# A change to a kernel

A Trainium2 kernel in raw Bass. Each change is traced through the code before it is run; then its result is given, and at the end why.

## The inputs

The reference program's inputs, by name, type and shape:

~~~text
L0_attn_x: float32 [4, 512, 128]
L0_attn_ln_g: float32 [128]
L0_attn_ln_b: float32 [128]
L0_attn_mh_g: float32 [8, 64]
L0_attn_mh_b: float32 [8, 64]
L0_attn_W_up_l: float32 [256, 128]
L0_attn_b_up_l: float32 [256]
L0_attn_W_up_r: float32 [512, 128]
L0_attn_b_up_r: float32 [512]
L0_attn_W_down: float32 [128, 512]
L0_attn_b_down: float32 [128]
L0_attn_conv_w: float32 [4]
L0_attn_conv_b: float32 []
L0_attn_W_skip: float32 [512, 256]
L0_attn_b_skip: float32 [512]
L0_attn_W_i: float32 [8, 256]
L0_attn_b_i: float32 [8]
L0_attn_W_f: float32 [8, 256]
L0_attn_b_f: float32 [8]
L0_attn_W_o: float32 [512, 256]
L0_attn_b_o: float32 [512]
L0_attn_W_q: float32 [512, 256]
L0_attn_b_q: float32 [512]
L0_attn_W_k: float32 [512, 256]
L0_attn_b_k: float32 [512]
L0_attn_W_v: float32 [512, 256]
L0_attn_b_v: float32 [512]
L0_ffn_w_router: float32 [128, 8]
L0_ffn_w1: float32 [8, 128, 512]
L0_ffn_b1: float32 [8, 512]
L0_ffn_w2: float32 [8, 512, 128]
L0_ffn_b2: float32 [8, 128]
~~~

## The kernel

This version passes the check below. Parts that the changes do not touch are left out, as marked.

~~~python
import math
from contextlib import ExitStack
import concourse.bass as bass
from concourse import mybir
F32 = mybir.dt.float32
F32R = mybir.dt.float32r
BF16 = mybir.dt.bfloat16
I32 = mybir.dt.int32
U32 = mybir.dt.uint32
ALU = mybir.AluOpType
ACT = mybir.ActivationFunctionType
AX_X = mybir.AxisListType.X
P = 128
D = 128
NT = 16
NB = 4
NC = 4
S = NC * P
NE = 8
# ... lines 20 to 23 left out
SLOT = D + 1
RING = 4
H = 8
HD = 64
HID = H * HD
# ... lines 29 to 35 stand in the diff
CAP = 15.0
NEG = -1.0e30
CONST = {}
_at = 0
for _n, _w in (("ident", 128), ("tri", 128), ("ones", 128), ("fill", 23), ("token", 16), ("rev", 8), ("thr", 16),
# ... lines 41 to 52 left out
class Steps:
    def __init__(self, eng, sem):
        self.eng, self.sem, self.base, self.n = eng, sem, 0, 0
# ... lines 56 to 58 left out
    def do(self, ins):
        self.did(ins)
        self.eng.wait_ge(self.sem, self.base + self.n)
    def settle(self):
        self.eng.wait_ge(self.sem, self.base + self.n)
    def loop(self, i, per):
        self.before = self.base + self.n
# ... lines 66 to 69 left out
def macaron(nc, x, consts, colpack, rowpack, w_router, w1, w2, b2, wul, wult, wurt, wqt, wkt, wskt, wvt, wot,
# ... lines 71 to 73 left out
    NFILL = -(-NSLOT // FROWS)
# ... lines 75 to 77 left out
    with ExitStack() as ctx:
        def sb(name, shape, dt=F32):
            return ctx.enter_context(nc.sbuf_tensor(name, shape, dt))
        def sem(name):
            return ctx.enter_context(nc.semaphore(name))
        bank = [ctx.enter_context(nc.psum_tensor(f"bank{i}", [P, 512], F32)) for i in range(8)]
        with ExitStack() as first:
            def whole(name, shape):
                return first.enter_context(nc.sbuf_tensor(name, shape, F32))
# ... lines 87 to 94 left out
        with ExitStack() as second:
            second.enter_context(nc.sbuf_tensor("BEFORE_XN1", [P, NE * FC * D + 4 * HID], F32))
            XN1 = second.enter_context(nc.sbuf_tensor("XN1", [P, NT, SLOT], F32))
# ... lines 98 to 104 left out
        X = sb("X", [P, NT, D])
# ... lines 106 to 108 left out
        W1 = sb("W1", [P, NE, W1C])
        B2 = sb("B2", [P, NE, D])
# ... lines 111 to 127 left out
        def const(name):
            a, w = CONST[name]
            return K[:, a:a + w]
# ... lines 131 to 138 left out
        XN = [XN0, XN1]
# ... lines 140 to 146 left out
        INCL = sb("INCL", [P, NE, NT])
        RK = sb("RK", [P, NT, NE])
# ... lines 149 to 152 left out
        EID, ROWNO = sb("EID", [P, 24], I32), sb("ROWNO", [P, 24], I32)
# ... lines 154 to 161 left out
        XBT = sb("XBT", [P, 2, P])
        W1R = sb("W1R", [P, 2, W1C])
# ... lines 164 to 214 left out
        OUT = sb("OUT", [P, HID])
        B2R = OUT[:, :].rearrange("p (j d) -> p j d", j=RING)
# ... lines 217 to 226 left out
        slots_filled = [sem(f"slots_filled_{f}") for f in range(2)]
        dve_step, pool_step = sem("dve_step"), sem("pool_step")
# ... lines 229 to 232 left out
        var_ready, rstd_ready, xn_ready = per_ffn("var_ready"), per_ffn("rstd_ready"), per_ffn("xn_ready")
# ... lines 234 to 236 left out
        ranks_full, pos_ready, scattered = per_ffn("ranks_full"), per_ffn("pos_ready"), per_ffn("scattered")
        scattered_early, roots_ready = sem("scattered_early"), sem("roots_ready")
        eid_ready, xb_loaded = per_ffn("eid_ready"), per_ffn_ring("xb_loaded")
        xbt_full, xbt_copied, w1_copied = per_ffn("xbt_full"), per_ffn("xbt_copied"), per_ffn("w1_copied")
# ... lines 241 to 251 left out
        pj_full, pj_free = sem("pj_full"), [sem(f"pj_free_{i}") for i in range(2)]
# ... lines 253 to 259 left out
        PJ = bank[0:2]
        TR, DM = bank[2], bank[3]
        SB = bank[4:6]
        NB_ = bank[6:8]
        EARLY_LOGITS, EARLY_RANKS = PJ[1], PJ[0]
        LATE_LOGITS, LATE_RANKS = bank[6], bank[7]
# ... lines 266 to 282 stand in the diff
            return dm_full, b * NDM + DM_USES.index(use) + 1
        def dm_read_at(b, use):
            return dm_free, b * NDM + DM_USES.index(use) + 2
        def tr_at(b, use):
            return b * NTR + TR_USES.index(use) + 1
        def tr_read_at(b, use):
            return tr_free, tr_at(b, use) + 1
# ... lines 290 to 298 stand in the diff
                for j in range(RING):
                    turn(RING * n + j, j, n)
            for j in range(NBLK % RING):
                turn(NBLK // RING * RING + j, j, NBLK // RING)
        GROUPS = [[(0, NT // 2), (NT // 2, NT)], [(0, NT - 4), (NT - 4, NT)]]
        TAIL = NBLK // RING * RING
        @block.sync
        def _(sp):
# ... lines 307 to 309 left out
            sp.dma_start(slots[0].rearrange("(p k) w -> p k w", p=P), FILL).then_inc(slots_filled[0], 16)
# ... lines 311 to 314 left out
            sp.dma_start(W1[:, :, :], w1).then_inc(ffn_loaded, 16)
            sp.dma_start(W2[:, :, :, :], w2).then_inc(ffn_loaded, 16)
            sp.dma_start(B2[:, :, :], b2.partition_broadcast(P)).then_inc(ffn_loaded, 16)
            for f in range(2):
                if f == 1:
                    for i in range(NFILL):
                        rows = slots[1][i * FROWS * P:(i + 1) * FROWS * P, :]
                        sp.dma_start(rows.rearrange("(p k) w -> p k w", p=P), FILL1[:, :, :]).then_inc(slots_filled[1], 16)
                    sp.wait_ge(*pj_full_at(NB - 1, "s3"))
# ... lines 324 to 330 left out
                def turn(k, j, n):
                    if isinstance(k, int) and k + RING >= NBLK:
                        return
                    sp.wait_ge(xbt_full[f], k + 1)
                    sp.wait_ge(idx_copied[f], k + 1)
                    if f == 1 and j == AHEAD - RING:
                        sp.wait_ge(eid_ready[f], 2)
                        sp.wait_ge(scattered[f], 16 * (NT - EARLY))
# ... lines 339 to 341 left out
                else:
                    sp.wait_ge(eid_ready[f], 1)
                first = [row_of(j) for j in range(RING)]
                if f == 1:
                    sp.wait_ge(scattered_early, 16 * EARLY)
# ... lines 347 to 353 left out
                for j in range(RING):
                    sp.wait_ge(y_sent[f][j], 16 * len(range(j, NBLK, RING)))
# ... lines 356 to 363 left out
        def _(pool):
            g = nc.gpsimd
            step = Steps(pool, pool_step)
# ... lines 367 to 376 left out
            step.settle()
            count(144, [[1, NC], [0, H]], 0, 0).then_inc(counted, 1)
            step.did(g.memset(FILL, 0.0))
            step.did(g.memset(FILL1[:, :, 0:D], 0.0))
            step.did(g.memset(FILL1[:, :, D:SLOT], 1.0e6))
            step.settle()
            def rstd(f, group):
# ... lines 384 to 391 stand in the diff
                                         in_=XN[f][:, t, :], in_offset=None).then_inc(done, 16)
            def ffn(f):
                if f == 0:
                    pool.wait_ge(first_loaded, 32)
                    g.tensor_copy(FILL[:, :, D], const("fill")).then_inc(fill_made, 1)
# ... lines 397 to 401 left out
                    pool.wait_ge(slots_filled[0], 16)
                    pool.wait_ge(pos_ready[0], 1)
                    pool.wait_ge(xn_ready[0], NT)
                    scatter(0, 0, NT, scattered[0])
                else:
                    pool.wait_ge(pos_ready[1], 2)
                    pool.wait_ge(xn_ready[1], NT)
# ... lines 409 to 419 left out
            def add_bdown(b):
                pool.wait_ge(u_ready, b + 1)
                g.tensor_tensor(UB[:, :, :], UB[:, :, :],
                                row("bdown", D).unsqueeze(1).to_broadcast([P, 4, D]), ALU.add).then_inc(ubd_ready, 1)
            def roots(b, c):
                pool.wait_ge(hvar_ready, b * NC + c + 1)
                g.tensor_tensor(HS[:, 3, :], HS[:, 2, :], MHALF[:, 0:H], ALU.pow).then_inc(roots_ready, 1)
            def head_norm(b, c):
# ... lines 428 to 432 left out
                step.do(g.tensor_tensor(H2[:, :, :], H2[:, :, :],
                                        row("mhg", HID).rearrange("p (h d) -> p h d", h=H), ALU.mult))
                pool.wait_ge(*pj_read_at(b, f"s{c}"))
                g.tensor_tensor(H2[:, :, :].rearrange("p h d -> p (h d)"), H2[:, :, :].rearrange("p h d -> p (h d)"),
                                SK[c], ALU.add).then_inc(hn_ready, 1)
            def sequence(b, last):
                if not last:
# ... lines 440 to 462 stand in the diff
            add_bdown(0)
            with pool.Fori(0, NB - 1) as b:
                step.loop(b, 3 * (NC - 1))
                sequence(b, False)
            step.looped(NB - 1)
            sequence(NB - 1, True)
            ffn(1)
        @block.scalar
        def _(act):
# ... lines 472 to 477 left out
            def xn_channels(f, q):
                if f == 0:
                    act.wait_ge(xt_full[f], q + 1)
                    done = xt_copied[f]
                elif q < 3:
                    act.wait_ge(*pj_full_at(NB - 1, f"xt{q}"))
                    done = pj_free[q % 2]
                else:
# ... lines 486 to 504 stand in the diff
                    for dst, src in ((WQT[:, :, :], wqt), (WKT[:, :, :], wkt), (WSKT[:, :, :], wskt),
                                     (WDT[:, :, :], wdt)):
                        act.dma_start(dst, src).then_inc(attn_loaded, 16)
                    act.wait_ge(consts_loaded, 16)
                    a.activation(IDB[:, :], ident, ACT.Copy)
                    a.activation(TRIB[:, :], const("tri"), ACT.Copy)
                    a.activation(ONESB[:, :], const("ones"), ACT.Copy)
                    a.activation(MASKB[:, :], const("mask"), ACT.Copy)
                    act.wait_ge(picks_ready, 1)
                    a.activation(SELQ[:, :, :].rearrange("p c (h s) -> p (c h) s", h=H),
                                 PICK[:, :, :].rearrange("p c h -> p (c h)").unsqueeze(2).to_broadcast([P, NC * H, P]),
                                 ACT.Copy).then_inc(constants_cast, 1)
                    act.wait_ge(fold_full, 2)
                    a.activation(WCH[:, :], bank[5][:, 0:256], ACT.Copy).then_inc(w_high, 1)
                    act.wait_ge(fold_full, 4)
# ... lines 520 to 528 stand in the diff
                        ins = a.activation(HT[:, j % 2, c, :], bank[2 + j % 2][:, c * P:(c + 1) * P], ACT.Relu,
                                           bias=W1R[:, j % 2, F + c:F + c + 1])
# ... lines 531 to 541 stand in the diff
                    exponentials(1)
            def head_in(b):
                act.wait_ge(*pj_full_at(b, "z"))
                a.activation(XTH[:, :], PJ[0][:, :], ACT.Copy).then_inc(xt_high, 1)
            def head_silu(b):
# ... lines 547 to 553 stand in the diff
                act.wait_ge(*pj_read_at(b, "x1"))
                a.activation(TH, YH, ACT.Tanh).then_inc(tanh_ready, 1)
            def round_xc(b):
                act.wait_ge(xc_ready, b + 2)
# ... lines 558 to 571 stand in the diff
                cols = DM[:, 0:2 * P].rearrange("p (i c r) -> p i c r", i=2, c=NC)
                per_chunk = DM[:, 2 * P:2 * P + 2 * NC * NP_].rearrange("p (i c m) -> p i c m", i=2, c=NC)
                a.activation(AC[:, :, :], cols[:, 0, :, 0:H], ACT.Copy)
                a.activation(EW[:, :, :], cols[:, 1, :, 0:H], ACT.Exp)
                a.activation(MINB[:, :, :], per_chunk[:, 1], ACT.Copy)
                a.activation(DEC[:, :, :], per_chunk[:, 0], ACT.Exp).then_inc(dm_free, 1)
# ... lines 578 to 584 stand in the diff
                elif what == "o":
                    a.activation(OT[:, c % 2, :], PJ[i][:, :], ACT.Tanh, scale=0.5).then_inc(pj_free[i], 1)
                elif what == "r":
                    a.activation(RTH[:, :], PJ[i][:, :], ACT.Tanh, scale=0.5).then_inc(rth_ready, 1)
                else:
                    a.activation(SK[c], PJ[i][:, :], ACT.Copy).then_inc(pj_free[i], 1)
            def decays(b, c, hf):
                n = b * NC + c
                act.wait_ge(pt_ready, 2 * n + 1)
                act.wait_ge(*dm_full_at(b, f"{('even', 'odd')[hf]}{c}"))
                for m in range(4):
                    h = 2 * m + hf
                    ins = a.activation(DT[:, hf, m, :], DM[:, m * P:(m + 1) * P], ACT.Exp, bias=AC[:, c, h:h + 1])
                ins.then_inc(dm_free, 1)
# ... lines 599 to 608 left out
            def out_t(b, c):
                act.wait_ge(*tr_full_at(b, f"o{c}"))
                a.activation(OUTT[:, :, :].rearrange("p m t -> p (m t)"), TR[:, :], ACT.Copy, scale=0.5)\
                    .then_inc(tr_free, 1)
            def chunk(b, c, last):
                nxt = (b, c + 1) if c < NC - 1 else None if last else (b + 1, 0)
                if c:
# ... lines 616 to 626 stand in the diff
                    take(*nxt, "o")
                state_decays(b, c)
                if c == NC - 1 and not last:
                    round_xc(b + 1)
                    head_gates(b + 1)
                if nxt:
# ... lines 633 to 643 stand in the diff
            def sequence(b, last):
                for c in range(NC):
# ... lines 646 to 662 left out
            def split_weights():
# ... lines 664 to 666 left out
                for high, weights, scale in ((WQH, WQT, 1.0), (WKH, WKT, HD ** -0.5), (WSKH, WSKT, 1.0)):
                    a.activation(high[:, :, :], weights[:, :, :], ACT.Copy, scale=scale).then_inc(w_high, 1)
# ... lines 669 to 687 left out
        def _(pe):
# ... lines 689 to 695 left out
            def xn_channels(f, q):
                if f == 0:
                    pe.wait_ge(x_loaded[q], 16)
# ... lines 699 to 705 stand in the diff
                    pe.wait_ge(xt_copied[f], q - 1)
                for j in range(4):
                    ins = t_.transpose(bank[q % 2][:, j * P:(j + 1) * P], X[:, 4 * q + j, :], ident)
                ins.then_inc(pj_full if f == 1 and q < 3 else xt_full[f], 1)
            def logits(f, q):
                if f == 0:
                    dst = bank[3]
                    pe.wait_ge(xt_copied[f], q + 1)
                    pe.wait_ge(router_ready, 1)
                else:
                    dst = LATE_LOGITS
                    pe.wait_ge(xt_copied[f], 1)
                    pe.wait_ge(hv_read, NB * NC + 1)
                for t in range(4 * q, 4 * q + 4):
                    ins = mm(dst[:, t * NE:(t + 1) * NE], XNT[:, q, t % 4 * P:(t % 4 + 1) * P], WRC[:, :])
                ins.then_inc(logits_full[f], 1)
            def early_logits(q):
                pe.wait_ge(*pj_read_at(NB - 1, f"xt{q}"))
                dst = pj_wait(NB - 1, "lg")
                for t in range(4 * q, 4 * q + 4):
                    ins = mm(dst[:, t * NE:(t + 1) * NE], XNT[:, q, t % 4 * P:(t % 4 + 1) * P], WRC[:, :])
                if q == 2:
                    ins.then_inc(pj_full, 1)
            def early_ranks():
                pe.wait_ge(onehot_ready[1], 1)
                pj_wait(NB - 1, "rk")
                oh = OH[:, 0:EARLY, :].rearrange("p t e -> p (t e)")
                n = EARLY * NE
                mm(EARLY_RANKS[:, 0:n], const("tri"), oh)
                mm(EARLY_RANKS[:, n:2 * n], const("ones"), oh).then_inc(pj_full, 1)
            def late_ranks():
                pe.wait_ge(onehot_ready[1], 2)
                pe.wait_ge(constants_cast, 1)
                n = NT - EARLY
                oh = OHB[:, :, :].rearrange("p t e -> p (t e)")
                mm(LATE_RANKS[:, 0:n * NE], TRIB[:, :], oh, True, False)
                for i in range(1, n):
                    mm(LATE_RANKS[:, i * NE:n * NE], ONESB[:, :], oh[:, 0:(n - i) * NE], False, i == n - 1)
                for i in range(n):
                    ins = mm(LATE_RANKS[:, n * NE:(n + 1) * NE], ONESB[:, :], oh[:, i * NE:(i + 1) * NE], i == 0, i == n - 1)
                ins.then_inc(ranks_full[1], 1)
            def ffn(f):
                if f == 0:
                    pe.wait_ge(first_loaded, 32)
                    mm(bank[3][:, 2 * P:2 * P + NE], const("ones"), WR[:, :]).then_inc(router_sum, 1)
                for q in range(3 * f, 4):
                    xn_channels(f, q)
# ... lines 753 to 761 stand in the diff
                    mm(bank[2][:, P:2 * P], const("ones"), oh).then_inc(ranks_full[f], 1)
# ... lines 763 to 765 left out
                    for j in range(2):
                        ins = mm(bank[4][:, j * D:(j + 1) * D], WULT[:, 3 + j * P:3 + (j + 1) * P], TZ[:, :])
# ... lines 768 to 771 left out
                    mm(bank[6][:, :], ident[0:1, :], row("br", HID)[0:1, :], False, True).then_inc(fold_full, 1)
                    pe.wait_ge(folds_ready, 3)
                    for i, w, bias in ((7, WVT, "bv"), (4, WOT, "bo")):
                        for j in range(2):
                            mm(bank[i][:, :], FOLD[:, j, :], w[:, j, :], j == 0, False)
                        mm(bank[i][:, :], ident[0:1, :], row(bias, HID)[0:1, :], False, True).then_inc(fold_full, 1)
# ... lines 778 to 786 left out
                pe.wait_ge(eid_ready[f], 1)
                def turn_x(k, j, n):
                    pe.wait_ge(xb_loaded[f][j], 16 * (n + 1))
                    t_.transpose(bank[j % 2][:, 0:P], XB[:, j, 0:D], ident).then_inc(xbt_full[f], 1)
                def up(k, j):
                    pe.wait_ge(xbt_copied[f], k + 1)
                    pe.wait_ge(w1_copied[f], k + 1)
# ... lines 794 to 798 left out
                def down(k, j, e):
# ... lines 800 to 803 left out
                    for c in range(FC):
                        ins = mm(bank[6 + j % 2][:, 0:D], HT[:, j % 2, c, :], W2[:, e, c, :], c == 0, c == FC - 1)
                    ins.then_inc(y_full[f], 1)
                def turn(k, j, n):
                    e = pe.value_load(EID[0:1, bass.ds(k, 1)], min_val=0, max_val=NE - 1)
                    if not (isinstance(k, int) and k + 2 >= NBLK):
                        turn_x(k + 2, (j + 2) % RING, n + (j + 2) // RING)
# ... lines 811 to 818 stand in the diff
                u = pj_uses(b).index(use)
                pe.wait_ge(pj_free[u % 2], b * (NPJ // 2) + u // 2 + 1)
                return PJ[u % 2]
            def dm_wait(b, use):
                pe.wait_ge(dm_free, b * NDM + DM_USES.index(use) + 1)
                return DM
            def tr_wait(b, use):
                pe.wait_ge(tr_free, tr_at(b, use))
# ... lines 827 to 833 left out
            def head_x(b):
                pe.wait_ge(*pj_read_at(b, "z"))
# ... lines 836 to 839 left out
            def head_gates(b):
                pe.wait_ge(xc_ready, b + 2)
                dst = pj_wait(b, "gates")
# ... lines 843 to 876 left out
            def project(b, c, what):
# ... lines 878 to 883 left out
                dst = pj_wait(b, f"{what}{c}")
# ... lines 885 to 889 left out
            def decays(b, c, hf):
                dm_wait(b, f"{('even', 'odd')[hf]}{c}")
                mm(DM[:, :], IDB[:, :], MASKB[:, :], True, False)
                for m in range(4):
                    h = 2 * m + hf
                    ins = mm(DM[:, m * P:(m + 1) * P], SELQ[:, c, h * P:(h + 1) * P], M3[:, :], False, m == 3)
                ins.then_inc(dm_full, 1)
# ... lines 897 to 901 left out
            def scores(b, c):
                if c == 0:
                    pe.wait_ge(*pj_read_at(b, "k2"))
                    pe.wait_ge(*pj_read_at(b, "k3"))
# ... lines 906 to 912 left out
            def from_state(b, c):
# ... lines 914 to 916 left out
                else:
                    pe.wait_ge(*tr_read_at(b, f"u{c - 1}"))
# ... lines 919 to 924 left out
            def to_state(b, c):
                pe.wait_ge(*pj_read_at(b, f"v{c}"))
                pe.wait_ge(*tr_read_at(b, f"k{c}"))
# ... lines 928 to 932 left out
            def values(b, c):
                pe.wait_ge(*pj_read_at(b, f"v{c}"))
# ... lines 935 to 951 left out
            def chunk(b, c, last):
                more = c < NC - 1
                nxt = (b, c + 1) if more else None if last else (b + 1, 0)
                if c:
                    decays(b, c, 0)
                    scores(b, c)
                else:
# ... lines 959 to 971 stand in the diff
                if nxt:
                    project(*nxt, "o")
                if more:
                    k_tokens(b, c + 1)
# ... lines 976 to 1001 stand in the diff
                head_columns(b)
                if between:
                    between()
                pe.wait_ge(m3_ready, b + 1)
                decays(b, 0, 0)
# ... lines 1007 to 1038 left out
        def _(dve):
            v = nc.vector
            step = Steps(dve, dve_step)
# ... lines 1042 to 1059 left out
            def layer_moments(f, group):
                lo, hi = GROUPS[f][group]
                for t in range(lo, hi):
                    if f == 0 and t % 4 == 0:
                        dve.wait_ge(x_loaded[t // 4], 16)
                    did(v.bn_stats(ST[:, t, :], X[:, t, :]))
                step.settle()
                moments(ST[:, lo:hi, :], LNA[:, :, lo:hi], D)
                v.tensor_scalar(LNA[:, 4, lo:hi], LNA[:, 3, lo:hi], 1e-5, None, ALU.add).then_inc(var_ready[f], 1)
# ... lines 1069 to 1072 left out
            def shift(f, group):
                lo, hi = GROUPS[f][group]
                dve.wait_ge(rstd_ready[f], group + 1)
# ... lines 1076 to 1108 left out
            def below_top(lo, hi, logits):
                return v.tensor_tensor(EX[:, lo:hi, :], logits, bc(RT[:, 0, lo:hi], [P, hi - lo, NE]), ALU.subtract)
            def scale_logits(f):
                v.tensor_tensor(EX[:, :, :], EX[:, :, :], bc(LNA[:, 5, :], [P, NT, NE]), ALU.mult).then_inc(shifted[f], 1)
            def early_choice():
# ... lines 1114 to 1120 stand in the diff
                did(v.tensor_scalar(CT[:, 0, :], const("rev"), -float(REGION * P), float(NE * REGION * P), ALU.mult, ALU.add))
                do(v.tensor_copy(TOTE[:, :, 0:EARLY], EARLY_RANKS[:, n:2 * n].rearrange("p (t e) -> p e t", e=NE)))
                do(v.tensor_tensor_scan(INCL[:, :, :].rearrange("p e t -> p (e t)"), const("reset16"),
                                        TOTE[:, :, :].rearrange("p e t -> p (e t)"), 0.0, ALU.mult, ALU.add))
                do(v.tensor_copy(CT[:, 1, :], INCL[:, :, EARLY - 1]))
            def early_route():
# ... lines 1127 to 1134 stand in the diff
            def early_blocks():
                do(v.tensor_tensor(CMP[:, :, :], bc(CT[:, 1, :], [P, NE, NT]),
                                   const("thr").unsqueeze(1).to_broadcast([P, NE, NT]), ALU.is_ge))
                do(v.tensor_reduce(CT[:, 2, :], CMP[:, :, :], AX_X, ALU.add))
                do(v.tensor_scalar(CT[:, 2, :], CT[:, 2, :], -1.0, None, ALU.add))
                do(v.tensor_tensor_scan(CT[:, 3, :], const("ones")[:, 0:NE], CT[:, 2, :], 0.0, ALU.mult, ALU.add))
                did(v.tensor_tensor(CT[:, 4, :], CT[:, 2, :], CT[:, 3, :], ALU.subtract))
                did(v.tensor_scalar(CT[:, 9, :], CT[:, 2, :], -1.0, float(REGION), ALU.mult, ALU.add))
                step.settle()
                do(v.tensor_scalar(CT[:, 4, :], CT[:, 4, :], float(AHEAD), 0.0, ALU.add, ALU.max))
                do(v.tensor_tensor(CT[:, 4, :], CT[:, 4, :], CT[:, 2, :], ALU.min))
                table(0, AHEAD, CT[:, 3, :])
                numbers(0, AHEAD)
            def numbers(at, n):
                did(v.tensor_scalar(ROWNO[:, at:at + n], ROWF[:, at:at + n], float(P), None, ALU.mult))
                do(v.tensor_scalar(EIDF[:, at:at + n], EIDF[:, at:at + n], float(NE - 1), None, ALU.min))
                v.tensor_copy(EID[:, at:at + n], EIDF[:, at:at + n]).then_inc(eid_ready[1], 1)
                dve.wait_ge(eid_ready[1], 2 if at else 1)
# ... lines 1153 to 1161 left out
            def late_route():
                n = NT - EARLY
                lgt = LATE_LOGITS[:, EARLY * NE:NT * NE].rearrange("p (t e) -> p t e", e=NE)
# ... lines 1165 to 1168 left out
                did(below_top(EARLY, NT, lgt))
                step.settle()
                dve.wait_ge(ranks_full[1], 1)
                do(v.tensor_tensor(RK[:, EARLY:NT, :], LATE_RANKS[:, 0:n * NE].rearrange("p (t e) -> p t e", e=NE),
                                   CT[:, 10, :].unsqueeze(1).to_broadcast([P, n, NE]), ALU.add))
                do(v.tensor_tensor(RK[:, EARLY:NT, :], RK[:, EARLY:NT, :], OHB[:, :, :], ALU.mult))
# ... lines 1175 to 1181 stand in the diff
                did(v.tensor_tensor(CT[:, 7, :], CT[:, 6, :], CT[:, 4, :], ALU.subtract))
                did(v.tensor_scalar(CT[:, 9, :], CT[:, 6, :], -1.0, float(REGION), ALU.mult, ALU.add))
# ... lines 1184 to 1189 stand in the diff
            def first_route():
                f = 0
                logits = bank[3][:, 0:NT * NE].rearrange("p (t e) -> p t e", e=NE)
# ... lines 1193 to 1211 left out
                v.tensor_copy(POS[:, :], RT[:, 4, :]).then_inc(pos_ready[f], 1)
# ... lines 1213 to 1219 left out
                v.tensor_copy(EID[:, :], EIDF[:, :]).then_inc(eid_ready[f], 1)
                dve.wait_ge(eid_ready[f], 1)
            def blocks(f):
                def copy_idx(k, j):
                    dve.wait_ge(xbt_full[f], k + 1)
                    if not (isinstance(k, int) and k < RING):
                        dve.wait_ge(y_sent[f][j], 4 * (k - j))
                    if f == 0:
                        v.tensor_copy(IDX[:, j:j + 1], XB[:, j, D:D + 1]).then_inc(idx_copied[f], 1)
# ... lines 1229 to 1232 left out
                def copy_w1(k, j):
                    e = dve.value_load(EID[0:1, bass.ds(k, 1)], min_val=0, max_val=NE - 1)
                    if not (isinstance(k, int) and k < 2):
                        dve.wait_ge(relu_act[f], k - 1)
                        dve.wait_ge(relu_dve[f], k - 1)
                    v.tensor_copy(B2R[:, j, :], B2[:, e, :])
                    v.tensor_copy(W1R[:, j % 2, :], W1[:, e, :]).then_inc(w1_copied[f], 1)
# ... lines 1240 to 1245 left out
                def add_b2(k, j):
                    dve.wait_ge(y_full[f], k + 1)
                    v.tensor_tensor(YB[:, j, :], bank[6 + j % 2][:, 0:D], B2R[:, j, :], ALU.add).then_inc(y_ready[f], 1)
                def turn(k, j, n):
                    def within(i):
                        return not (isinstance(k, int) and k + i >= NBLK)
                    if within(1):
                        relu(k + 1, (j + 1) % RING)
                        copy_idx(k + 1, (j + 1) % RING)
# ... lines 1255 to 1268 stand in the diff
                    scale_logits(1)
                    shares(1)
# ... lines 1271 to 1377 left out
            def scale_norm(b):
                dve.wait_ge(a_rstd, b + 1)
                v.tensor_tensor(ZB[:, :, 1:], UB[:, :, 1:], bc(LA[:, 7, :], [P, 4, D - 1]), ALU.mult).then_inc(z_ready, 1)
                dve.wait_ge(z_ready, b + 1)
                v.tensor_tensor(UB[:, :, :], UB[:, :, :], bc(LA[:, 6, :], [P, 4, D]), ALU.mult).then_inc(u_ready, 1)
# ... lines 1383 to 1396 left out
            def low_xt(b):
                dve.wait_ge(xt_high, b + 1)
                v.tensor_tensor(XTL[:, :], PJ[0][:, :], XTH[:, :].bitcast(F32), ALU.subtract).then_inc(pj_free[0], 1)
            def low_xc(b):
                dve.wait_ge(xc_high, b + 1)
                dve.wait_ge(*pj_full_at(b, "gates"))
# ... lines 1403 to 1410 left out
            def gate_scans(b):
                dve.wait_ge(*pj_read_at(b, "gates"))
# ... lines 1413 to 1440 left out
            def take_k(b, c):
                if c == 0:
                    dve.wait_ge(*dm_read_at(b, "columns"))
                dve.wait_ge(*tr_full_at(b, f"k{c}"))
                v.tensor_tensor(KW[:, c % 2, :, :], TR[:, :].rearrange("p (h d) -> p h d", h=H),
# ... lines 1446 to 1452 stand in the diff
                n = b * NC + c
                dve.wait_ge(st_full, 2 * n + hf + 1)
                dve.wait_ge(*dm_read_at(b, f"{('even', 'odd')[hf]}{c}"))
                v.tensor_tensor(PT[:, hf, :, :].rearrange("p m t -> p (m t)"), SB[hf][:, :],
                                DT[:, hf, :, :].rearrange("p m t -> p (m t)"), ALU.mult).then_inc(pt_ready, 1)
# ... lines 1458 to 1461 left out
            def new_state(b, c):
# ... lines 1463 to 1468 left out
                dve.wait_ge(*tr_read_at(b, f"u{c}"))
            def centre(b, c):
# ... lines 1471 to 1483 left out
                dve.wait_ge(*pj_read_at(b, f"o{c}"))
# ... lines 1485 to 1495 left out
            def norm_products(b, c):
                dve.wait_ge(roots_ready, b + c - 2 if c == 3 and not (isinstance(b, int) and b == NB - 1) else b + c - 1)
# ... lines 1498 to 1500 left out
                dve.wait_ge(*pj_read_at(b, f"s{c}"))
                v.tensor_tensor(flat, flat, SK[c], ALU.add).then_inc(hn_ready, 1)
            def gate(b, c):
                dve.wait_ge(hn_ready, b * NC + c + 2)
                dve.wait_ge(*pj_read_at(b, f"r{c}"))
# ... lines 1506 to 1509 left out
            def update_x(b, c):
                dve.wait_ge(*tr_full_at(b, f"d{c}"))
                t = X[:, bass.ds(b * 4 + c, 1), :].rearrange("p a d -> p (a d)")
# ... lines 1513 to 1518 stand in the diff
                    take_k(b, 0)
                if c >= 2:
# ... lines 1521 to 1532 stand in the diff
                    gate_scans(b + 1)
                    take_r(b + 1, 0)
# ... lines 1535 to 1543 stand in the diff
                    scale_norm(b + 1)
                if more:
# ... lines 1546 to 1553 left out
            def sequence(b, last):
                for c in range(NC):
                    chunk(b, c, last)
# ... lines 1557 to 1577 stand in the diff
            reset_state()
# ... lines 1579 to 1591 left out
            dve.wait_ge(*tr_read_at(NB - 1, "d3"))
# ... lines 1593 to 1615 left out
def kernel(**inputs):
# ... lines 1617 to 1635 left out
    gates = np.zeros((P, 2, 40), np.float32)
# ... lines 1637 to 1655 left out
~~~

## The check

Each version is built for the chip and then run in the instruction-level simulator with its race detector on. The run must end, and the outputs must be finite and agree with the reference within bounds. A version can fail by a data race, a semaphore race, a deadlock, NaN or inf, wrong values, a read of memory that it has not written, or a refusal by the build. The simulator fills memory that was never written with NaN and refuses most reads of bytes that still belong to an earlier tile.

## Change 1, to the kernel above

~~~diff
--- before.py
+++ after.py
@@ -29,7 +29,7 @@
 NP_ = H // 2
 EARLY = NT - 4
 AHEAD = 5
-AMID = 7
+AMID, AMORE = 4, 9
 REGION = NT
 NSLOT = NE * REGION + NBLK - AHEAD
 FROWS = 4
@@ -266,17 +266,17 @@
         PJ_USES = ["z", "x0", "x1", "v0", "o0", "gates", "r0", "q0", "q1", "q2", "q3", "k0", "k1", "k2", "k3", "s0",
                    *(f"{what}{c}" for c in range(1, NC) for what in "vors")]
         NPJ = len(PJ_USES)
-        LAST_USES = [*PJ_USES, "xt0", "xt1", "xt2", "lg", "rk"]
+        LAST_USES = [*PJ_USES[:16], "xt0", "xt1", "xt2", "lg", *PJ_USES[16:20], "rk", *PJ_USES[20:]]
         def pj_uses(b):
             return LAST_USES if isinstance(b, int) and b == NB - 1 else PJ_USES
         TR_USES = ["k0", "k1", "u0", "k2", "u1", "o0", "d0", "k3", "u2", "o1", "d1", "o2", "d2", "o3", "d3"]
         NTR = len(TR_USES)
-        def pj_bank(use):
-            return LAST_USES.index(use) % 2
+        def pj_bank(b, use):
+            return pj_uses(b).index(use) % 2
         def pj_full_at(b, use):
             return pj_full, b * NPJ + pj_uses(b).index(use) + 1
         def pj_read_at(b, use):
-            return pj_free[pj_bank(use)], b * (NPJ // 2) + pj_uses(b).index(use) // 2 + 2
+            return pj_free[pj_bank(b, use)], b * (NPJ // 2) + pj_uses(b).index(use) // 2 + 2
         DM_USES = ["carry", "columns", *(f"{what}{c}" for c in range(NC) for what in ("even", "odd", "state"))]
         NDM = len(DM_USES)
         def dm_full_at(b, use):
@@ -290,9 +290,11 @@
         def tr_full_at(b, use):
             return tr_full, tr_at(b, use)
         block = ctx.enter_context(nc.Block())
-        def over_blocks(eng, turn, between=None):
+        def over_blocks(eng, turn, between=None, after=()):
             for j in range(RING):
                 turn(j, j, 0)
+                if j < len(after):
+                    after[j]()
             if between:
                 between()
             with eng.Fori(1, NBLK // RING) as n:
@@ -384,8 +386,8 @@
                 lo, hi = GROUPS[f][group]
                 pool.wait_ge(var_ready[f], group + 1)
                 g.tensor_tensor(LNA[:, 5, lo:hi], LNA[:, 4, lo:hi], MHALF[:, lo:hi], ALU.pow).then_inc(rstd_ready[f], 1)
-            def token_numbers(f):
-                step.do(g.tensor_copy(XN[f][:, :, D], const("token")))
+            def token_numbers(f, lo=0, hi=NT):
+                step.do(g.tensor_copy(XN[f][:, lo:hi, D], const("token")[:, lo:hi]))
             def scatter(f, lo, hi, done):
                 for t in range(lo, hi):
                     g.indirect_dma_start(out=slots[f], out_offset=bass.IndirectOffsetOnAxis(ap=POS[:, t:t + 1], axis=0),
@@ -440,23 +442,28 @@
                     norms(b + 1)
                 else:
                     rstd(1, 0)
+                    pool.wait_ge(*pj_full_at(b, "k3"))
+                    token_numbers(1, 0, EARLY)
                 head_norm(b, 0)
+                if last:
+                    pool.wait_ge(slots_filled[1], 16 * NFILL)
+                    pool.wait_ge(pos_ready[1], 1)
+                    pool.wait_ge(xn_ready[1], AMID)
+                    scatter(1, 0, AMID, scattered_early)
                 head_norm(b, 1)
                 if not last:
                     add_bdown(b + 1)
                     head_norm(b, 2)
                     roots(b, 3)
                     return
+                pool.wait_ge(xn_ready[1], EARLY)
+                scatter(1, AMID, AMORE, scattered_early)
+                roots(b, 2)
+                scatter(1, AMORE, EARLY, scattered_early)
                 pool.wait_ge(*pj_full_at(b, "s3"))
-                token_numbers(1)
-                roots(b, 2)
+                token_numbers(1, EARLY, NT)
                 roots(b, 3)
-                pool.wait_ge(slots_filled[1], 16 * NFILL)
-                pool.wait_ge(pos_ready[1], 1)
-                pool.wait_ge(xn_ready[1], EARLY)
-                scatter(1, 0, AMID, scattered_early)
                 rstd(1, 1)
-                scatter(1, AMID, EARLY, scattered_early)
             ffn(0)
             pool.wait_ge(cols_loaded, 48)
             norms(0)
@@ -486,19 +493,33 @@
                     act.wait_ge(xt_full[f], 1)
                     done = xt_copied[f]
                 a.activation(XNT[:, q, :], bank[q % 2][:, :], ACT.Copy).then_inc(done, 1)
-            def layer_norm(f, group):
+            def layer_norm(f, group, tiles=None):
                 act.wait_ge(shift_ready[f], group + 1)
-                for t in range(*GROUPS[f][group]):
+                for t in range(*(tiles or GROUPS[f][group])):
                     a.activation(XN[f][:, t, 0:D], X[:, t, :], ACT.Identity, scale=LNA[:, 5, t:t + 1],
                                  bias=LNA[:, 6, t:t + 1]).then_inc(xn_ready[f], 1)
+            def first_weights():
+                act.wait_ge(eid_ready[1], 1)
+                for k in range(2):
+                    e = act.value_load(EID[0:1, k:k + 1], min_val=0, max_val=NE - 1)
+                    a.activation(B2R[:, k, :], B2[:, e, :], ACT.Copy)
+                    a.activation(W1R[:, k, :], W1[:, e, :], ACT.Copy).then_inc(w1_copied[1], 1)
+            def x_block(f, k, j):
+                act.wait_ge(xbt_full[f], k + 1)
+                a.activation(XBT[:, j % 2, :], bank[j % 2][:, 0:P], ACT.Copy).then_inc(xbt_copied[f], 1)
             def exponentials(f):
                 act.wait_ge(shifted[f], 1)
                 a.activation(EX[:, :, :], EX[:, :, :], ACT.Exp).then_inc(exp_ready[f], 1)
             def ffn(f):
+                if f == 1:
+                    first_weights()
                 for q in range(3 * f, 4):
                     xn_channels(f, q)
                 if f == 0:
                     layer_norm(0, 0)
+                else:
+                    x_block(1, 0, 0)
+                    x_block(1, 1, 1)
                 layer_norm(f, 1)
                 if f == 0:
                     exponentials(0)
@@ -520,9 +541,6 @@
                     act.wait_ge(skip_bias_ready, 1)
                     for high, i in ((WURH, 6), (WVH, 7), (WOH, 4)):
                         a.activation(high[:, :], bank[i][:, :], ACT.Copy).then_inc(w_high, 1)
-                def x_block(k, j):
-                    act.wait_ge(xbt_full[f], k + 1)
-                    a.activation(XBT[:, j % 2, :], bank[j % 2][:, 0:P], ACT.Copy).then_inc(xbt_copied[f], 1)
                 def relu(k, j):
                     act.wait_ge(h_full[f], 2 * k + 1)
                     for c in range(2):
@@ -531,11 +549,12 @@
                     ins.then_inc(relu_act[f], 1)
                 def turn(k, j, n):
                     if not (isinstance(k, int) and k + 2 >= NBLK):
-                        x_block(k + 2, (j + 2) % RING)
+                        x_block(f, k + 2, (j + 2) % RING)
                     if not (isinstance(k, int) and k + 1 >= NBLK):
                         relu(k + 1, (j + 1) % RING)
-                x_block(0, 0)
-                x_block(1, 1)
+                if f == 0:
+                    x_block(0, 0, 0)
+                    x_block(0, 1, 1)
                 relu(0, 0)
                 over_blocks(act, turn)
                 if f == 1:
@@ -547,7 +566,7 @@
                 act.wait_ge(xc_ready, b + 1)
                 for j in range(2):
                     act.wait_ge(*pj_full_at(b, f"x{j}"))
-                    i = pj_bank(f"x{j}")
+                    i = pj_bank(b, f"x{j}")
                     a.activation(YH[:, j, :], PJ[i][:, :], ACT.Identity, scale=0.5, bias=HBX[:, j:j + 1])\
                      .then_inc(pj_free[i], 1)
                 act.wait_ge(*pj_read_at(b, "x0"))
@@ -558,14 +577,14 @@
                 a.activation(XCH[:, :, :], XC[:, :, :], ACT.Copy).then_inc(xc_high, 1)
             def head_gates(b):
                 act.wait_ge(*pj_full_at(b, "gates"))
-                i = pj_bank("gates")
+                i = pj_bank(b, "gates")
                 a.activation(TIF[:, 1, :], PJ[i][:, P:2 * P], ACT.Tanh, scale=1.0 / CAP, bias=BIF[:, 1:2])
                 a.activation(TIF[:, 0, :], PJ[i][:, 0:P], ACT.Tanh, scale=1.0 / CAP, bias=BIF[:, 0:1])\
                  .then_inc(pj_free[i], 1)
             def head_qk(b, m):
                 use = f"q{m}" if m < 4 else f"k{m - 4}"
                 act.wait_ge(*pj_full_at(b, use))
-                i = pj_bank(use)
+                i = pj_bank(b, use)
                 a.activation(QKT[:, m, :], PJ[i][:, :], ACT.Identity, bias=col("bq", m)).then_inc(pj_free[i], 1)
             def head_columns(b):
                 act.wait_ge(*dm_full_at(b, "columns"))
@@ -578,7 +597,7 @@
                 act.wait_ge(*dm_read_at(b, "columns"))
             def take(b, c, what):
                 act.wait_ge(*pj_full_at(b, f"{what}{c}"))
-                i = pj_bank(f"{what}{c}")
+                i = pj_bank(b, f"{what}{c}")
                 if what == "v":
                     a.activation(VX[:, c % 2, :, 0:HD], PJ[i][:, :].rearrange("p (h d) -> p h d", h=H), ACT.Copy)\
                         .then_inc(pj_free[i], 1)
@@ -616,11 +635,15 @@
                     decays(b, c, 0)
                 if c >= 2:
                     out_t(b, c - 2)
-                if last and c == 3:
+                if last and c == 0:
+                    xn_channels(1, 0)
+                    xn_channels(1, 1)
+                    decays(b, 0, 1)
                     xn_channels(1, 2)
                 if nxt:
                     take(*nxt, "v")
-                decays(b, c, 1)
+                if not (last and c == 0):
+                    decays(b, c, 1)
                 if c:
                     squares(b, c - 1)
                 if nxt:
@@ -633,11 +656,8 @@
                     take(*nxt, "r")
                 if c < NC - 1:
                     take(*nxt, "s")
-                elif last:
-                    layer_norm(1, 0)
-                if last and c == 2:
-                    xn_channels(1, 0)
-                    xn_channels(1, 1)
+                if last and c < 2:
+                    layer_norm(1, 0, (c * EARLY // 2, (c + 1) * EARLY // 2))
                 if c == 2 and not last:
                     head_in(b + 1)
                     head_silu(b + 1)
@@ -699,7 +719,7 @@
                 else:
                     pe.wait_ge(*tr_read_at(q, "d3"))
                 if f == 1 and q == 3:
-                    pe.wait_ge(*pj_read_at(NB - 1, "lg"))
+                    pe.wait_ge(*pj_read_at(NB - 1, "r3"))
                 elif f == 1:
                     pj_wait(NB - 1, f"xt{q}")
                 elif q >= 2:
@@ -753,9 +773,7 @@
                     if q > 3 * f:
                         logits(f, q - 1)
                 logits(f, 3)
-                if f == 1:
-                    late_ranks()
-                else:
+                if f == 0:
                     pe.wait_ge(onehot_ready[f], 1)
                     oh = OH[:, :, :].rearrange("p t e -> p (t e)")
                     mm(bank[2][:, 0:P], const("tri"), oh)
@@ -811,8 +829,12 @@
                     if not (isinstance(k, int) and k + 1 >= NBLK):
                         up(k + 1, (j + 1) % RING)
                     down(k, j, e)
+                if f == 1:
+                    pe.wait_ge(*pj_read_at(NB - 1, "s3"))
                 turn_x(0, 0, 0)
                 turn_x(1, 1, 0)
+                if f == 1:
+                    late_ranks()
                 up(0, 0)
                 over_blocks(pe, turn, lambda: pe.wait_ge(eid_ready[f], 1 + f))
             def pj_wait(b, use):
@@ -959,13 +981,18 @@
                     k_tokens(b, 0)
                 if c >= 2:
                     transpose_out(b, c - 2)
-                if last and c == 3:
+                if last and c == 0:
+                    xn_channels(1, 0)
+                    xn_channels(1, 1)
+                    decays(b, 0, 1)
                     xn_channels(1, 2)
+                    for q in range(3):
+                        early_logits(q)
                 if nxt:
                     project(*nxt, "v")
-                decays(b, c, 1)
+                if not (last and c == 0):
+                    decays(b, c, 1)
                 if last and c == 3:
-                    early_logits(0)
                     state_decays(b, c)
                 if c >= 2:
                     down_out(b, c - 2)
@@ -976,26 +1003,20 @@
                 elif not last:
                     state_decays(b, c)
                     head_gates(b + 1)
-                if last and c == 3:
-                    early_logits(1)
-                    early_logits(2)
-                elif more:
+                if more:
                     state_decays(b, c)
                 if nxt:
                     project(*nxt, "r")
                 if more:
                     project(b, c + 1, "s")
+                if last and c == 0:
+                    early_ranks()
                 if c == 2 and not last:
                     head_z(b + 1)
                 from_state(b, c)
                 if more:
                     to_state(b, c)
                 values(b, c)
-                if last and c == 2:
-                    xn_channels(1, 0)
-                    xn_channels(1, 1)
-                if last and c == 3:
-                    early_ranks()
                 if c == 2 and not last:
                     head_x(b + 1)
             def open_sequence(b, between=None):
@@ -1114,7 +1135,7 @@
                 lgt = EARLY_LOGITS[:, 0:EARLY * NE].rearrange("p (t e) -> p t e", e=NE)
                 dve.wait_ge(*pj_full_at(NB - 1, "lg"))
                 choose(1, 0, EARLY, lgt, OH[:, 0:EARLY, :])
-                below_top(0, EARLY, lgt).then_inc(pj_free[pj_bank("lg")], 1)
+                below_top(0, EARLY, lgt).then_inc(pj_free[pj_bank(NB - 1, "lg")], 1)
             def early_firsts():
                 n = EARLY * NE
                 dve.wait_ge(*pj_full_at(NB - 1, "rk"))
@@ -1127,8 +1148,10 @@
                 n = EARLY * NE
                 do(v.tensor_tensor(INCL[:, :, :], INCL[:, :, :], TOTE[:, :, :], ALU.subtract))
                 do(v.tensor_tensor(INCL[:, :, :], INCL[:, :, :], bc(CT[:, 0, :], [P, NE, NT]), ALU.add))
-                do(v.tensor_tensor(RK[:, 0:EARLY, :], EARLY_RANKS[:, 0:n].rearrange("p (t e) -> p t e", e=NE),
-                                   INCL[:, :, 0:EARLY].rearrange("p e t -> p t e"), ALU.add))
+                v.tensor_tensor(RK[:, 0:EARLY, :], EARLY_RANKS[:, 0:n].rearrange("p (t e) -> p t e", e=NE),
+                                INCL[:, :, 0:EARLY].rearrange("p e t -> p t e"), ALU.add)\
+                    .then_inc(pj_free[pj_bank(NB - 1, "rk")], 1)
+                dve.wait_ge(*pj_read_at(NB - 1, "rk"))
                 do(v.tensor_tensor(RK[:, 0:EARLY, :], RK[:, 0:EARLY, :], OH[:, 0:EARLY, :], ALU.mult))
                 do(v.tensor_reduce(RT[:, 4, 0:EARLY], RK[:, 0:EARLY, :], AX_X, ALU.add))
                 v.tensor_copy(POS[:, 0:EARLY], RT[:, 4, 0:EARLY]).then_inc(pos_ready[1], 1)
@@ -1175,7 +1198,7 @@
                 do(v.tensor_reduce(RT[:, 4, EARLY:NT], RK[:, EARLY:NT, :], AX_X, ALU.add))
                 v.tensor_copy(POS[:, EARLY:NT], RT[:, 4, EARLY:NT]).then_inc(pos_ready[1], 1)
                 do(v.tensor_tensor(CT[:, 5, :], LATE_RANKS[:, n * NE:(n + 1) * NE], CT[:, 1, :], ALU.add))
-            def late_blocks():
+            def late_counts():
                 do(v.tensor_tensor(CMP[:, :, :], bc(CT[:, 5, :], [P, NE, NT]),
                                    const("thr").unsqueeze(1).to_broadcast([P, NE, NT]), ALU.is_gt))
                 do(v.tensor_reduce(CT[:, 6, :], CMP[:, :, :], AX_X, ALU.add))
@@ -1184,6 +1207,7 @@
                 step.settle()
                 did(v.tensor_tensor(CT[:, 9, 0:NE - 1], CT[:, 9, 0:NE - 1], CT[:, 4, 1:NE], ALU.add))
                 do(v.tensor_tensor_scan(CT[:, 8, :], const("ones")[:, 0:NE], CT[:, 7, :], 0.0, ALU.mult, ALU.add))
+            def late_blocks():
                 table(AHEAD, NBLK - AHEAD, CT[:, 8, :])
                 do(v.tensor_scalar(ROWF[:, AHEAD:NBLK], ROWF[:, AHEAD:NBLK], CT[:, 4, 0:1], None, ALU.add))
                 numbers(AHEAD, NBLK - AHEAD)
@@ -1255,14 +1279,13 @@
                     if within(3):
                         copy_w1(k + 3, (j + 3) % RING)
                     add_b2(k, j)
-                copy_w1(0, 0)
-                copy_w1(1, 1)
-                if f == 1:
-                    late_blocks()
+                if f == 0:
+                    copy_w1(0, 0)
+                    copy_w1(1, 1)
                 copy_idx(0, 0)
                 relu(0, 0)
                 copy_w1(2, 2)
-                over_blocks(dve, turn)
+                over_blocks(dve, turn, after=(late_counts, late_blocks) if f == 1 else ())
                 if f == 0:
                     low_weights()
                 else:
@@ -1446,7 +1469,7 @@
                                 bc(EW[:, c, :], [P, H, HD]), ALU.mult).then_inc(tr_free, 1)
             def take_r(b, c):
                 dve.wait_ge(rth_ready, b * NC + c + 1)
-                i = pj_bank(f"r{c}")
+                i = pj_bank(b, f"r{c}")
                 v.scalar_tensor_tensor(out=GR[c], in0=RTH[:, :], scalar=1.0, in1=PJ[i][:, :],
                                        op0=ALU.add, op1=ALU.mult).then_inc(pj_free[i], 1)
             def weigh(b, c, hf):
@@ -1513,6 +1536,9 @@
                 v.tensor_tensor(t, t, TR[:, 0:D], ALU.add).then_inc(tr_free, 1)
             def chunk(b, c, last):
                 more = c < NC - 1
+                if last and c == 0:
+                    dve.wait_ge(*tr_read_at(NB - 2, "d3"))
+                    layer_moments(1, 0)
                 if c:
                     weigh(b, c, 0)
                 else:
@@ -1521,12 +1547,16 @@
                     update_x(b, c - 2)
                 if c:
                     variance(b, c - 1)
-                if more:
-                    take_k(b, c + 1)
-                weigh(b, c, 1)
+                if last and c == 0:
+                    weigh(b, 0, 1)
+                    early_choice()
+                    take_k(b, 1)
+                else:
+                    if more:
+                        take_k(b, c + 1)
+                    weigh(b, c, 1)
                 scale_q(b, c)
                 if last and c == 3:
-                    early_choice()
                     norm_products(b, 2)
                 if c == 3 and not last:
                     low_xc(b + 1)
@@ -1535,9 +1565,11 @@
                 if more:
                     take_r(b, c + 1)
                 if last and c == 0:
-                    layer_moments(1, 0)
-                if last and c == 2:
                     shift(1, 0)
+                    early_firsts()
+                    early_route()
+                if last and c == 1:
+                    early_blocks()
                 if c == 0 and not last:
                     norm_moments(b + 1)
                 if c == 1 and not last:
@@ -1557,21 +1589,15 @@
                 if not last:
                     reset_state()
                     gate_rows(b + 1)
-                if last:
-                    early_firsts()
                 variance(b, 3)
                 if not last:
                     gate_copies(b + 1)
-                if last:
-                    early_route()
                 update_x(b, 2)
                 norm_products(b, 3)
                 gate(b, 3)
                 if not last:
                     add_u(b + 1)
                     weigh(b + 1, 0, 0)
-                else:
-                    early_blocks()
                 update_x(b, 3)
             ffn(0)
             add_u(0)
~~~

### Trace

1. Hunks in order.
- AMID 4, AMORE 9: early scatter cuts.
- LAST_USES: xt0, xt1, xt2, lg, rk move inside the last sequence's PJ uses. pj_bank takes b.
- over_blocks: an `after` list.
- Pool: token_numbers gets a range, and scatter pieces go between head norms.
- ACT: layer_norm gets tiles; first_weights writes B2R and W1R slots 0 and 1; x_block is hoisted; xn_channels moves to chunk 0 and layer_norm to chunks 0 and 1.
- PE: transposes, early logits and early ranks move to chunk 0; late_ranks goes behind turn_x; a wait on s3 is added.
- DVE: the early routing chain moves to chunks 0 and 1; RK's producer increments pj_free; late_blocks is split and runs after turns 0 and 1.

2. LAST_USES positions. s0 is 15, xt0 16, xt1 17, xt2 18, lg 19, v1 20, o1 21, r1 22, s1 23, rk 24, v2 25, o2 26, r2 27, s2 28, v3 29, o3 30, r3 31, s3 32. The transposes write `bank[q % 2]`: 0, 1, 0, matching 16, 17, 18. `EARLY_LOGITS, EARLY_RANKS = PJ[1], PJ[0]` matches 19 and 24. PE issue order in chunk 0 is xt0, xt1, xt2, lg, v1, o1, r1, s1, rk, the list's order. Banks of v2 onwards flip, and every reader printed takes pj_bank(b, use). Inside Fori b is no int, so PJ_USES applies; the b+1 uses taken there are below 16, where both lists agree.

3. Does every use have one read increment? xt0 to xt2: ACT, `done = pj_free[q % 2]`. lg: DVE below_top, bank 1. rk: now DVE's RK add, bank 0. v, o, s: ACT; r: DVE. Bank 0 in b=3 has even positions 0 to 32, 17 reads. s3's wait is 42+16+2=60, which equals 42+17+1 if the initial free count is one, as pj_wait's `+1` implies. r3: 42+15+2=59, with 16 odd positions. DVE's wait on rk is 42+12+2=56; the next bank 0 use, o2, waits on the same value at the PE, so no other increment can stand in.

4. Deadlock in chunk 0? PE: k_tokens(3,0), xt0 (needs k3 read by ACT), xt1 (needs s0 read), decays(3,0,1), xt2, logits. ACT: xt0, xt1, decays(3,0,1), xt2, v1, in the same order. ACT decays waits pt_ready 2n+1, met by DVE's `weigh(b, c, 1)` in chunk 3 of sequence 2. DVE: weigh(3,0,1), then early_choice waiting for lg. PE's o1 waits for lg's read, and early_choice needs nothing from o1. take_k(3,1) comes after early_choice; PE's k_tokens(3,1) comes after o1. No cycle.

5. PE early_ranks waits for onehot_ready 1 (early_choice) and r1's read (take_r, before early_firsts on DVE). r1's tanh on ACT precedes layer_norm, which waits for shift_ready. DVE shift waits for rstd_ready 1, and Pool issues rstd(1,0) before token_numbers and head_norm. new_state and from_state work stands behind these on both sides. The chain ends.

6. X reads: PE transposes tiles 0 to 11. xn_channels(q) waits `tr_read_at(q, "d3")`; for q=2 sequence 2's d3 precedes k0 of sequence 3 in TR order. DVE waits for the same before layer_moments. update_x in sequence 3 writes tiles 12 to 15 only. Disjoint.

7. Pool in the last sequence: rstd, wait k3, token columns 0 to 11, head_norm 0, scatter 0..3 (needs pos_ready 1 from chunk 0 and xn_ready 4 of the 6 tiles from chunk 0), head_norm 1, wait xn_ready 12 (ACT chunk 1), scatter 4..8, roots(3,2), scatter 9..11. Sum 12, as `16 * EARLY` wants. roots_ready: 3 from the loop, then 4 and 5; norm_products asks 4 and 5. Neither early_route nor ACT's chunk 1 layer_norm waits for head_norm 1, so no cycle is visible.

8. XN1 lies over older storage. Does writing it from chunk 0 hit live weights? Its base is past `NE * FC * D + 4 * HID`. The weights live until s3 are those of v, o, r and s; q and k die at k3, the use Pool waits for and ACT has itself read before chunk 0. Which tensors really lie there is in lines 87 to 104, left out. The printed guard is consistent with the k3 split, and tiles 12 to 15 still wait for s3. XNT's earlier writes rest on hidden allocation likewise.

9. first_weights: ACT waits eid_ready[1] 1, given by early_blocks in DVE chunk 1. `B2R = OUT[...]`: OUT's last readers are the PE transposes for o3, and ACT's out_t for c=3 waits for that tr use before ffn(1). B2R slots 0 and 1 are thus free. W1 and B2 were used in ffn(0).

10. w1_copied[1] now has two incrementing engines. DVE's first is copy_w1(2,2), behind `dve.wait_ge(relu_act[f], k - 1)` = 1. ACT's relu(0) follows both ACT copies in ACT's queue, which the Trainium skill gives as strict FIFO. So waits 1 and 2 can be met only by ACT. ACT reads W1R as bias only after h_full, which PE raises after w1_copied. DVE's add_b2(0) reads ACT's B2R after y_full, behind the same chain.

11. PE in ffn(1): xn_channels(3) into bank 1 after r3's read; logits into bank 6 after xt_copied 1; turn_x(0) into bank 0 after s3's read; turn_x(1) into bank 1, whose xt3 content ACT has read by xt_copied 1. ACT's order is first_weights, xt3, x_block 0 and 1, layer_norm(1,1), matching. turn_x needs xb_loaded, hence early scatters only, so late_ranks behind it cannot wait for late scatters.

12. Banks 6 and 7 after late_ranks: down(0) writes bank 6 while late logits might be read? down needs relu_dve, which DVE issues after late_route. late_counts reads neither bank, since late_route took the totals into CT[:, 5]. Banks 6 and 7 are free by then.

13. Late split by trips. DVE turn 0: relu 1, idx 1, w1 3, add 0, late_counts. Turn 1: relu 2, idx 2, w1 4 (EID[4], inside AHEAD=5), add 1, late_blocks. Turn 2: w1 5, after numbers has waited. SP waits eid_ready 2 first for block 5, PE wants block 5 in turn 3, and DVE's late_blocks needs y_full 2, from PE turn 1 with blocks 2 and 3 loaded. PE's EID loads before `between` reach 3. No cycle. CT values stay untouched by the turns printed.

14. eid_ready 1 now comes early; SP still waits for s3 before it loads XB, and for scattered_early 192. numbers' waits 1 and 2 are unchanged.

15. Weighing: no printed line fails. The riskiest new access is the early XN1 write over retired weights, closed as far as visible by the k3 wait and ACT's own head_qk read; next is ACT's B2R over OUT, closed by out_t's wait. The remaining risk is an unseen overlay, which would be a data race. The forecast is a pass.

Verdict before the run: it passes the check (chance of passing: 73 in 100).

### Result

The version passed the check.

## Why change 1 passed

A near version failed with a data race:

~~~text
PsumBankConflict: PSUM bank conflict (core 0): DVE READ(bank0) and the earlier PE WRITE(bank0) both use PSUM bank 0, partitions 0-31, and nothing orders them: the earlier instruction is PE instruction #1754 and engine DVE is only synchronized with PE instructions through #1753.
Prior Instruction I-3390 :  PE Matmult wait:S[xb_loaded_1_0]>=16 out=[dt.float32@bank0_set:[[512, 128], [1, 128]]] in=[dt.float32@K_set:[[1111, 128], [1, 128]], dt.float32@XB_set:[[516, 128], [1, 128]]] start_tensor_calc=True stop_tensor_calc=True is_transpose=True tile_size=(128, 128) tile_position=(0, 0)  update:S[xbt_full_1]++1
[cut]
~~~

From that version to this one:

~~~diff
--- before.py
+++ after.py
@@ -263,5 +263,5 @@
         NB_ = bank[6:8]
         EARLY_LOGITS, EARLY_RANKS = PJ[1], PJ[0]
-        LATE_LOGITS, LATE_RANKS = PJ[0][:, 2 * P:3 * P], PJ[0][:, 3 * P:4 * P]
+        LATE_LOGITS, LATE_RANKS = bank[6], bank[7]
         PJ_USES = ["z", "x0", "x1", "v0", "o0", "gates", "r0", "q0", "q1", "q2", "q3", "k0", "k1", "k2", "k3", "s0",
                    *(f"{what}{c}" for c in range(1, NC) for what in "vors")]
@@ -737,5 +737,4 @@
                     pe.wait_ge(xt_copied[f], 1)
                     pe.wait_ge(hv_read, NB * NC + 1)
-                    pe.wait_ge(*pj_read_at(NB - 1, "s3"))
                 for t in range(4 * q, 4 * q + 4):
                     ins = mm(dst[:, t * NE:(t + 1) * NE], XNT[:, q, t % 4 * P:(t % 4 + 1) * P], WRC[:, :])
@@ -831,4 +830,6 @@
                         up(k + 1, (j + 1) % RING)
                     down(k, j, e)
+                if f == 1:
+                    pe.wait_ge(*pj_read_at(NB - 1, "s3"))
                 turn_x(0, 0, 0)
                 turn_x(1, 1, 0)
~~~

The place most easily broken is the PE order in the second ffn: `logits(f, 3)`, then `turn_x(0, 0, 0)`, with `late_ranks()` now behind both transposes. Its `onehot_ready[1]` wait no longer stands before the first transpose, so nothing there makes PE wait for DVE's late choice. `turn_x` writes `bank[j % 2]`, bank 0 for block 0. `LATE_LOGITS, LATE_RANKS = bank[6], bank[7]` keeps DVE's late reads off it.

The near version put both in `PJ[0]`, bank 0, at columns 256 to 383 and 384 to 511. The message names the transpose of `XB`, PE #1754, waiting on `xb_loaded_1_0`, and a DVE read of bank 0 ordered only through #1753. #1753 is likely the last logits matmul and the read `late_route`'s; the message names neither. The columns are disjoint from the transpose's 0 to 127, which does not help: the message and the Trainium skill's PSUM page both count the bank and quadrant, not the address.

The s3 wait covers ACT's read of bank 0, so it moved from the logits to `turn_x`, the first new writer there. It orders no late DVE read; with the late tiles in banks 6 and 7, the transposes need no such order.

On a chip. No chip run of this version is shown, and a pass in the simulator leaves that open.

The trace in hindsight. The forecast was right. Steps 11 and 12 decided it: `turn_x(0)` in bank 0 after s3's read, late logits in bank 6, DVE done with banks 6 and 7 before `down`. They never asked what would happen if the late tiles shared bank 0, the near version's fault, and the ranking put XN1 first. Recounted: s3 waits for 60, r3 for 59, rk for 56; the scatters give 4 + 5 + 3 = 12. Step 8 rested on left-out allocations, step 9 on left-out OUT uses, and step 12 on the left-out call place of `late_route` and waits in `down`. The pass settles the doubts about the XN1 overlay and OUT for the simulator only.

To carry over. When a matmul group is moved behind other PE writes, list the waits that moved with it, and check that no tile another engine still reads lies in a PSUM bank those writes use, even at disjoint columns.
